# Top-capacity routed feed-forward and linear attention with seven-product block matrix multiplication

A Trainium2 kernel in Tile, and a series of changes to it. Each change is traced through the code, then its result is given.

The first part walks blocks of 512 rows: it normalises them into `xnd`, computes router logits, forms running key/value sums stored in `kvs`, and picks the rows of each expert through `lst`. The second part takes two groups of 1024 chosen rows and runs block matrix products, each as seven products of quarter matrices in the orders `ROWS` and `COLS`, with every operand held as a high and a low F32R part inside a `Unit`. Five quarter buffers in `raw` rotate between the left and right weights, tiles of tag `s4` hold gathered and turned rows, and two `ps` tiles accumulate in PSUM. Work is hung on steps `n` and on the phases of `PHASES`, and the last loop runs it in that order. `tc.manual_schedule` keeps PE, DVE, Activation and SP in written order there, while Tile inserts the semaphores and hands out slots.

## The inputs

The reference program's inputs, by name, type and shape:

~~~text
L0_attn_x: float32 [4, 1024, 1024]
L0_attn_Wq: float32 [1024, 1024]
L0_attn_bq: float32 [1024]
L0_attn_Wk: float32 [1024, 1024]
L0_attn_bk: float32 [1024]
L0_attn_Wv: float32 [1024, 1024]
L0_attn_bv: float32 [1024]
L0_attn_Wo: float32 [1024, 1024]
L0_attn_bo: float32 [1024]
L0_ffn_router_w: float32 [8, 1024]
L0_ffn_w1: float32 [4096, 1024]
L0_ffn_b1: float32 [4096]
L0_ffn_w2: float32 [1024, 4096]
L0_ffn_b2: float32 [1024]
~~~

## The kernel

This version passes the check below. Parts that the changes do not touch are left out, as marked.

~~~python
from contextlib import ExitStack
import concourse.bass as bass
import concourse.tile as tile
from concourse import mybir
from concourse._compat import with_exitstack
from concourse.masks import make_identity, make_upper_triangular
F32 = mybir.dt.float32
F32R = mybir.dt.float32r
BF16 = mybir.dt.bfloat16
I32 = mybir.dt.int32
AF = mybir.ActivationFunctionType
ALU = mybir.AluOpType
AX = mybir.AxisListType
PSUM = bass.MemoryType.PSUM
DRAM = bass.MemoryType.DRAM
P = 128
NT = 4096
D = 1024
NF = 4096
NE = 8
CAP = 256
NSEL = NE * CAP
HEAD = NSEL + CAP
L = 1024
BT = 512
NJ = BT // P
DC = D // P
NQ = 4
SQ = 32
NA = P // SQ
FQ = D // NA
NB = BT // SQ
KC = 2
NK = DC // KC
NC = NT // P
EPS = 1e-5
NXIN = 4
TP = 2 * BT
NP = NSEL // TP
AHEAD = 3
# ... lines 41 to 57 left out
):
    nc = tc.nc
    cp = ctx.enter_context(tc.tile_pool(name="const", bufs=1))
    dp = ctx.enter_context(tc.tile_pool(name="dp", bufs=1, space=DRAM))
    big = ctx.enter_context(tc.tile_pool(name="big", bufs=2))
    early = ctx.enter_context(tc.tile_pool(name="early", bufs=1))
    ht = early.tile([P, 4, BT], F32, name="ht")
    first = ctx.enter_context(ExitStack())
    gone = ctx.enter_context(ExitStack())
    kp = first.enter_context(tc.tile_pool(name="kp", bufs=1))
    wp = first.enter_context(tc.tile_pool(name="wp", bufs=AHEAD))
    tp = first.enter_context(tc.tile_pool(name="tp", bufs=2))
    xp = gone.enter_context(tc.tile_pool(name="xp", bufs=2, side="right"))
    wrp = gone.enter_context(tc.tile_pool(name="wrp", bufs=AHEAD, side="right"))
    trp = first.enter_context(tc.tile_pool(name="trp", bufs=2, space=PSUM))
    mmp = first.enter_context(tc.tile_pool(name="mmp", bufs=4, space=PSUM))
    xnd = dp.tile([nt, D], F32, name="xnd")
    kvs = dp.tile([nt, D], F32, name="kvs")
    lst = dp.tile([nt, 2], I32, name="lst")
    xtd = [dp.tile([7 * 2 * P, 4 * BT], F32, name=f"xtd_{p}") for p in range(NP)]
    ident = kp.tile([P, P], F32, name="ident")
    make_identity(nc, ident)
    tri = kp.tile([P, P], BF16, name="tri")
    make_upper_triangular(nc, tri, val=1.0, diag=True)
    ones_b = kp.tile([P, P], BF16, name="ones_b")
    nc.gpsimd.memset(ones_b, 1.0)
    ones = kp.tile([P, BT], F32, name="ones")
    nc.gpsimd.memset(ones, 1.0)
    mhalf = kp.tile([P, 1], F32, name="mhalf")
    nc.gpsimd.memset(mhalf, -0.5)
    acol = cp.tile([P, 1], F32, name="acol")
    for a in range(NA):
        nc.gpsimd.memset(acol[a * SQ : (a + 1) * SQ], float(a))
    ssum = kp.tile([2 * NE, NE], F32, name="ssum")
    nc.gpsimd.tensor_tensor(
        ssum, ident[: 2 * NE, 0:NE], ident[: 2 * NE, NE : 2 * NE], ALU.add
    )
    x0 = big.tile([P, 2, NJ, D], F32, tag="xt", name="x0")
    for j in range(NJ):
        nc.sync.dma_start(x0[:, 0, j], x[j * P : (j + 1) * P, :])
    lg = kp.tile([P, NE, NC], F32, name="lg")
    carry = kp.tile([P, 6 * DC], F32, name="carry")[:, :DC]
    def load_piece(src, n):
        wr = wrp.tile([P, DC, P], F32, tag="wr", name=f"wr_{n}")
        nc.sync.dma_start(wr, src)
        return wr
    def split_piece(pool, wr, n):
        ws = pool.tile([P, 2, DC, P], F32R, tag="ws", name=f"ws_{n}")
        split((ws[:, 0], ws[:, 1]), wr)
        return ws
    class Stream:
        def __init__(self, pool, ahead, srcs, name):
            self.pool, self.ahead, self.srcs, self.name = pool, ahead, srcs, name
            self.loaded, self.split, self.used = [], [], 0
        def load(self, upto):
            while len(self.loaded) < min(upto, len(self.srcs)):
                n = f"{self.name}{len(self.loaded)}"
                self.loaded.append(load_piece(self.srcs[len(self.loaded)], n))
        def prepare(self, upto):
            while len(self.split) < min(upto, len(self.srcs)):
                j = len(self.split)
                self.load(j + 1)
                self.split.append(split_piece(self.pool, self.loaded[j], f"{self.name}{j}"))
        def next(self, ahead=None):
            i = self.used
            self.used += 1
            self.prepare(i + (ahead or self.ahead))
            self.load(i + 2 * self.ahead - 1)
            return self.split[i]
    def products(ps, ws, mv, c0=0, c1=BT):
        for k in range(DC):
            nc.tensor.matmul(ps, ws[:, 0, k], mv[:, 0, k, c0:c1], start=k == 0, stop=False)
            nc.tensor.matmul(ps, ws[:, 0, k], mv[:, 1, k, c0:c1], start=False, stop=False)
            nc.tensor.matmul(ps, ws[:, 1, k], mv[:, 0, k, c0:c1], start=False, stop=k == DC - 1)
    def split(dst, src):
        nc.scalar.copy(dst[0], src)
        nc.vector.tensor_tensor(dst[1], src, dst[0].bitcast(F32), ALU.subtract)
    def apart(ins, group):
        tc.declare_no_dep(ins.ins, group=group, reason="rows of their own")
        tc.add_to_no_dep_group(group, ins.ins)
    tasks = []
    def put(items, at=0, every=1):
        for i, stages in enumerate(items):
            for k, stage in enumerate(stages, at + i * every):
                while len(tasks) <= k:
                    tasks.append([])
                if stage:
                    tasks[k].append(stage)
    def step():
        if tasks:
            for t in tasks.pop(0):
                t()
    def finish():
        while tasks:
            step()
    def moments(xin, n):
        st = tp.tile([P, 2, 6], F32, tag="st", name=f"st_{n}")
        for h in range(2):
            nc.vector.bn_stats(st[:, h], xin[:, h * 512 : (h + 1) * 512])
        mv = tp.tile([P, 2], F32, tag="mv", bufs=3, name=f"mv_{n}")
        nc.vector.bn_aggr(mv, st)
        ve = tp.tile([P, 1], F32, tag="ve", bufs=3, name=f"ve_{n}")
        nc.vector.tensor_scalar(ve, mv[:, 1:2], EPS, None, ALU.add)
        r = tp.tile([P, 1], F32, tag="r", bufs=3, name=f"r_{n}")
        nc.gpsimd.tensor_tensor(r, ve, mhalf, ALU.pow)
        return mv, ve, r
    def normed(xin, mv, ve, r, n, xn=None):
        t = tp.tile([P, 1], F32, tag="nt", name=f"nt_{n}")
# ... lines 166 to 168 left out
        if xn is None:
            xn = xp.tile([P, D], F32, tag="xn", name=f"xn_{n}")
        nc.vector.tensor_scalar(xn, xin, mv[:, 0:1], r, ALU.subtract, ALU.mult)
        return xn
    def by_quarter(rows_ap, r0, n, c0=0, w=FQ):
        return [
            rows_ap[r0 : r0 + n * SQ, a * FQ + c0 : a * FQ + c0 + w].rearrange(
                "(b j) f -> j b f", j=SQ
            )
            for a in range(NA)
        ]
    def part_of(t, a):
        return t[a * SQ : (a + 1) * SQ]
    in_order = [False]
    def in_turn(ins):
        if not in_order[0]:
            tc.keep_in_program_order(ins)
    def turned(dst, g):
        t = nc.vector.transpose(
            dst.rearrange("p c (b j) -> p b c j", j=SQ),
            g.rearrange("p (b c i) -> p b c i", b=NA, i=SQ),
        )
        in_turn(t)
    def columns(xt, c0, c1):
        w = xt.shape[-1]
        return slice(c0 % w, c0 % w + c1 - c0)
    def into_xt(xt, j, pt):
        cols = columns(xt, j * P, (j + 1) * P)
        split((xt[:, 0, :, cols], xt[:, 1, :, cols]), pt)
    def turn_rows(xt, j, g, n):
        pt = trp.tile([P, DC, P], F32, tag="tr", name=f"pt_{n}")
        turned(pt, g)
        into_xt(xt, j, pt)
    def by_chunk(t, order):
        return t.rearrange(f"p ({order} i) -> p a c i", a=NA, c=DC)
    def first_items(xt):
        def item(j):
            t = {}
            xj, nj = x0[:, 0, j], x0[:, 1, j]
            def stats():
                t["m"] = moments(xj, f"0_{j}")
            def turn():
                pt = trp.tile([P, DC, P], F32, tag="tr", name=f"pt_0_{j}")
                for c in range(DC):
                    nc.tensor.transpose(pt[:, c], nj[:, c * P : (c + 1) * P], ident)
                into_xt(xt, j, pt)
            def norm():
                normed(by_chunk(xj, "a c"), *t["m"], f"0_{j}", by_chunk(nj, "c a"))
            return stats, norm, turn
        return [item(j) for j in range(NJ)]
    def prep_item(xt, b, j, store):
# ... lines 220 to 222 left out
        def rows_in():
            t["x"] = xp.tile([P, D], F32, tag="xin", bufs=NXIN, name=f"xin_{n}")
            nc.sync.dma_start(t["x"], x[r0 : r0 + P, :])
        def stats():
            if store:
                nc.sync.dma_start(out[r0 : r0 + P, :], t["x"])
            t["m"] = moments(t["x"], n)
        def norm():
            t["n"] = normed(t["x"], *t["m"], n)
        def norm_out():
            nc.sync.dma_start(xnd[r0 : r0 + P, :], t["n"])
        def norm_in():
            g = xp.tile([P, D], F32, tag="xin", bufs=NXIN, name=f"xg_{n}")
            for a, src in enumerate(by_quarter(xnd, r0, NA)):
                nc.sync.dma_start(part_of(g, a).rearrange("p (b f) -> p b f", b=NA), src)
            t["g"] = g
# ... lines 239 to 242 left out
    def router(xt, b, j0, j1):
        w = (j1 - j0) * P
        cols = columns(xt, j0 * P, j1 * P)
        pl = mmp.tile([P, BT], F32, tag="mm", name=f"pl_{b}_{j0}")[:, :w]
# ... lines 247 to 252 left out
        lt = tp.tile([2 * NE, BT], F32, tag="t512", bufs=5, name=f"lt_{b}_{j0}")
        nc.scalar.copy(lt[:, :w], pl[: 2 * NE])
        def total():
            pr = mmp.tile([P, NJ, NE], F32, tag="mm", name=f"pr_{b}_{j0}")
# ... lines 257 to 263 left out
    def router_item(xt, b, j0=0, j1=NJ):
        t = {}
        def logits():
            t["total"] = router(xt, b, j0, j1)
        return [logits, lambda: t["total"]()]
    def put_block(xt, b, at, j0=0, j1=NJ, store=True):
        for j, k in zip(range(j0, j1), at):
            put([prep_item(xt, b, j, store)], k)
        put([router_item(xt, b, j0, j1)], at[j1 - j0 - 1] + 8)
    def elu1(ps, bcol, n, w):
        kb = tp.tile([P, BT], F32, tag="t512", bufs=5, name=f"kb_{n}")[:, :w]
        nc.scalar.activation(kb, ps, AF.Identity, bias=bcol)
        ex = tp.tile([P, BT], F32, tag="t512", bufs=5, name=f"ex_{n}")[:, :w]
# ... lines 277 to 281 left out
    stores = []
    def store_sums(**queue):
        while stores:
            stores.pop(0)(**queue)
    class Part:
        def __init__(self, xt, b, c0=0, c1=BT):
            self.xt, self.b, self.c0, self.c1 = xt, b, c0, c1
            self.w, self.r0 = c1 - c0, b * BT + c0
            self.x0 = columns(xt, c0, c1).start
            self.nb = self.w // SQ
        def chunk(self, e):
            self.n = f"{self.b}_{self.c0}_{e}"
            self.ps = [
                mmp.tile([P, BT], F32, tag="mm", name=f"p{a}_{self.n}")[:, : self.w]
                for a in "kv"
            ]
        def products(self, i, ws, c0=0, c1=None):
            c1 = self.w if c1 is None else c1
            products(self.ps[i][:, c0:c1], ws, self.xt, self.x0 + c0, self.x0 + c1)
        def keys(self, e):
            self.ph = elu1(self.ps[0], bk[:, e : e + 1], self.n, self.w)
        def sums(self, e, end=False):
            ph, w, r0 = self.ph, self.w, self.r0
            nc.vector.scalar_tensor_tensor(
                ph, self.ps[1], bv[:, e : e + 1], ph, ALU.add, ALU.mult
            )
            ks = tp.tile([P, BT], F32, tag="t512", bufs=5, name=f"ks_{self.n}")[:, :w]
            nc.vector.tensor_tensor_scan(
                ks, ones[:, :w], ph, 0.0 if r0 % L == 0 else carry[:, e : e + 1],
                ALU.mult, ALU.add,
            )
            nc.vector.tensor_copy(carry[:, e : e + 1], ks[:, w - 1 : w])
            h, c = divmod(e, DC // 2)
            if c == 0:
                tag, bufs, nb = ("ke", 1, self.nb) if end else ("kr", 2, NB)
                self.rows = kq.tile(
                    [P, nb, DC // 2, SQ], F32, tag=tag, bufs=bufs, name=f"kr_{self.n}"
                )
            nc.vector.transpose(
                self.rows[:, : self.nb, c], ks.rearrange("p (b j) -> p b j", j=SQ)
            )
            if c == DC // 2 - 1:
                def store(t=self.rows[:, : self.nb], queue=nc.scalar):
                    for a, dst in enumerate(by_quarter(kvs, r0, self.nb, h * FQ // 2, FQ // 2)):
                        queue.dma_start(dst, part_of(t, a).rearrange("p b c i -> p b (c i)"))
                stores.append(store)
# ... lines 328 to 357 left out
    def routing(rp, ncol):
        def t3(name, dt=F32):
            return rp.tile([P, NE, ncol], dt, name=f"{name}_{ncol}")
        def t2(name, dt=F32):
            return rp.tile([P, ncol], dt, name=f"{name}_{ncol}")
        def over_e(a):
            return a.rearrange("p e c -> p c e")
        def wide(a):
            return a.unsqueeze(1).to_broadcast([P, NE, ncol])
# ... lines 367 to 372 left out
        oh = rp.tile([P, NE, 2, ncol], BF16, name=f"oh_{ncol}")
        ohf = oh.rearrange("p e k c -> p (e k c)")
        keep_on = rp.tile([P, NE, 2 * ncol], F32, name=f"keep_on_{ncol}")
        rank = t3("rank")
        work = rp.tile([P, NE, 2, ncol], F32, name=f"work_{ncol}")
        row = rp.tile([P, ncol, 2], I32, name=f"row_{ncol}")
# ... lines 379 to 409 left out
        def places():
            pp = mmp.tile([P, 512], F32, tag="mm", name=f"pp_{ncol}")[:, :w]
            nc.tensor.matmul(pp, tri, ohf, start=True, stop=True)
            pa = mmp.tile([P, 512], F32, tag="mm", name=f"pa_{ncol}")[:, :w]
            nc.tensor.matmul(pa, ones_b, ohf, start=True, stop=True)
            cnt = rp.tile([P, NE], F32, name=f"cnt_{ncol}")
# ... lines 416 to 419 left out
            inc = rp.tile([P, w], F32, name=f"inc_{ncol}")
# ... lines 421 to 435 left out
        def slots():
            p2 = mmp.tile([P, 2, ncol], F32, tag="mm", name=f"p2_{ncol}")
# ... lines 438 to 461 left out
    def new_xt(n):
        return big.tile([P, 2, DC, BT], F32R, tag="xt", name=f"xt_{n}")
    class Slots:
        def __init__(self, s):
            self.s = s
            self.it = cp.tile([P, NJ, 2], I32, name=f"it_{s}")
            self.half = cp.tile([P, 2, NJ], I32, name=f"half_{s}")
            self.raw = cp.tile([P, NB, 1], I32, name=f"raw_{s}")
            self.at = cp.tile([P, NB, 1], I32, name=f"at_{s}")
            self.eighth = cp.tile([P, 2, NB], I32, name=f"eighth_{s}")
        def places(self):
# ... lines 473 to 482 left out
            )
        def load(self):
            rows_ap = lst[self.s * BT : (self.s + 1) * BT, :]
            in_turn(nc.gpsimd.dma_start(self.it, rows_ap.rearrange("(j p) w -> p j w", p=P)))
            for h in range(2):
                nc.gpsimd.tensor_scalar(
                    self.eighth[:, h], self.at[:, :, 0], 2.0, float(h), ALU.mult, ALU.add
                )
                nc.gpsimd.tensor_scalar(
                    self.half[:, h], self.it[:, :, 0], 2.0, float(h), ALU.mult, ALU.add
                )
        def weight(self, j):
            return self.it.bitcast(F32)[:, j, 1:2]
        def quarters(self, g, src, j):
            for b in range(NA):
                gather(
                    g[:, b * FQ : (b + 1) * FQ],
                    src.rearrange("n (a f) -> (n a) f", a=NA),
                    self.at[:, j * NA + b],
                )
        def eighths(self, g, src, h, j):
            for b in range(NA):
                gather(
                    g[:, b * P : (b + 1) * P],
                    src.rearrange("n (a h f) -> (n a h) f", a=NA, h=2),
                    self.eighth[:, h, j * NA + b : j * NA + b + 1],
                )
    def gather(dst, src, idx):
        in_turn(
            nc.gpsimd.indirect_dma_start(
                out=dst,
                out_offset=None,
                in_=src,
                in_offset=bass.IndirectOffsetOnAxis(ap=idx, axis=0),
            )
        )
    def xprep_items(p, buf):
        def item(j):
            g, v = {}, {}
            def fetch():
                for i in range(2):
                    g[i] = buf(f"g{p}_{j}_{i}")
                    slots[2 * p + i].quarters(g[i], xnd, j)
            def turn():
                for i in range(2):
                    r = buf(f"x{p}_{j}_{i}")
                    turned(r.rearrange("p (c t) -> p c t", c=DC), g[i])
                    v[0, i], v[1, i] = r[:, :BT], r[:, BT:]
            def out_of(i, src):
                o = buf(f"o{p}_{j}_{i}")
                oh = o.bitcast(F32R).rearrange("p (u h k t) -> h p u k t", u=2, h=2, k=2)
                split((oh[0], oh[1]), src.rearrange("p (u k t) -> p u k t", u=2, k=2))
                dst = xtd[p].rearrange("(i u p) (s t) -> i u p s t", i=7, u=2, s=4)[i - 1]
                for u, ou in enumerate(o.rearrange("p (u s t) -> u p s t", u=2, s=4)):
                    nc.gpsimd.dma_start(dst[u, :, :, j * P : (j + 1) * P], ou)
            def plain():
                out_of(1, v[0, 0])
                out_of(2, v[1, 0])
            def sums():
                t = buf(f"t{p}_{j}")
                v["t1"], v["t2"] = t[:, :BT], t[:, BT:]
                nc.vector.tensor_tensor(v["t1"], v[0, 1], v[0, 0], ALU.subtract)
                nc.vector.tensor_tensor(v["t2"], v[1, 1], v["t1"], ALU.subtract)
                out_of(6, v["t2"])
            def sums2():
                nc.vector.tensor_tensor(v[0, 1], v[1, 1], v[0, 1], ALU.subtract)
                nc.vector.tensor_tensor(v[1, 0], v[1, 0], v["t2"], ALU.subtract)
                out_of(7, v[0, 1])
                out_of(5, v["t1"])
            def rest():
                out_of(4, v[1, 0])
                out_of(3, v[1, 1])
            return fetch, turn, plain, sums, sums2, rest
        return [item(j) for j in range(NJ)]
    def kv_srcs(blocks):
        return [w[e] for _ in range(blocks) for e in range(DC) for w in (wk, wv)]
    nhead = nt // BT
    chead = nt % BT
    srcs = kv_srcs(nhead)
    stream = Stream(wp, AHEAD, srcs, "w")
    stream.load(2)
    bs = cp.tile([P, 3 * DC + NF // P], F32, name="bs")
    nc.sync.dma_start(bs, bias)
    bq, bk, bv = (bs[:, i * DC : (i + 1) * DC] for i in range(3))
    b1 = bs[:, 3 * DC :]
    rw_raw = kp.tile([P, DC, NE], F32, name="rw_raw")
    nc.sync.dma_start(rw_raw, rw)
    rws = kp.tile([P, DC, 2 * NE], F32R, name="rws")
    def store_x0():
        for j in range(NJ):
            nc.sync.dma_start(out[j * P : (j + 1) * P, :], x0[:, 0, j])
    def store_n0(j):
        xn = xp.tile([P, D], F32, tag="xn", name=f"n0_{j}")
        nc.vector.tensor_copy(by_chunk(xn, "a c"), by_chunk(x0[:, 1, j], "c a"))
        nc.sync.dma_start(xnd[j * P : (j + 1) * P, :], xn)
    order = {mybir.EngineType.PE, mybir.EngineType.DVE, mybir.EngineType.Activation}
    kq = first.enter_context(tc.tile_pool(name="kq", bufs=2))
    slots = [Slots(s) for s in range(NSEL // BT)]
    def chosen_items():
        def item(i, j):
            g = xp.tile([P, D], F32, tag="xin", bufs=NXIN, name=f"gx_{i}_{j}")
            def turn():
                turned(
                    work[:, 2 * i : 2 * i + 2, :, j * P : (j + 1) * P].rearrange(
                        "p h c t -> p (h c) t"
                    ),
                    g,
                )
            slots[i].quarters(g, xnd, j)
            return turn
        return [lambda i=i, j=j: item(i, j) for i in range(2) for j in range(NJ)]
    def chosen_sums():
        nc.vector.tensor_tensor(work[:, 2], work[:, 3], work[:, 2], ALU.subtract)
        nc.vector.tensor_tensor(ht, work[:, 2], work[:, 0], ALU.add)
    def left_quarter(dst, src, i, j):
        nc.sync.dma_start(
            dst.rearrange("p m (k f) -> p m k f", k=4),
            src[4 * i : 4 * i + 4, :, 4 * j : 4 * j + 4].rearrange("m p k f -> p m k f"),
        )
    later = {}
    uid = [0]
    def name(n):
        uid[0] += 1
        return f"{n}_{uid[0]}"
    class Unit:
        def __init__(self, side, i):
            pool = later["fu" if (i + 1) % 3 < 2 else "fp"]
            self.t = pool.tile(
                [P, 2, 2 * BT], F32R, tag=f"{side}{(i + 1) % 3}", name=name(side)
            )
        def cast(self, src):
            self.src = src
            shape = dict(a=src.shape[1])
            self.parts = [self.t[:, h].rearrange("p (a f) -> p a f", **shape) for h in range(2)]
            nc.scalar.copy(self.parts[0], src)
        def low(self):
            nc.vector.tensor_tensor(
                self.parts[1], self.src, self.parts[0].bitcast(F32), ALU.subtract
            )
    def by_chunks(t):
        return [t[:, 2 * u : 2 * u + 2] for u in range(2)]
    def by_blocks(t):
        return [t[:, :, u * 2 * P : (u + 1) * 2 * P] for u in range(2)]
    raw = [early.tile([P, 4, BT], F32, name=f"raw_{i}") for i in range(2)]
    begun = {"a": [], "b": []}
    def room_for_units():
        gone.close()
        later["fu"] = ctx.enter_context(
            tc.tile_pool(name="fu", bufs=1, side="right", reuse_waits="tile")
        )
    def first_units():
        for side, parts in (("a", by_blocks(raw[0])), ("b", by_chunks(work[:, 0]))):
            for u in range(2):
                begun[side].append(Unit(side, 2 + u))
                begun[side][u].cast(parts[u])
        for u in range(2):
            for side in "ab":
                begun[side][u].low()
    with tc.manual_schedule(engines=order), tc.tile_pool(name="rp", bufs=1) as rp:
# ... lines 642 to 649 left out
        def router_weights():
            split((rws[:, :, 0:NE], rws[:, :, NE : 2 * NE]), rw_raw)
        xh = None
        for b in range(nhead):
# ... lines 654 to 661 left out
            if b == nhead - 3 and chead:
                xh = kp.tile([P, 2, DC, BT // 2], F32R, name="xh")
                put_block(xh, nhead, (8, 10), 0, chead // P)
            if b == nhead - 2:
# ... lines 666 to 668 left out
                put([[route[4]]], at=16)
                put([[sl.places] for sl in slots[:2]], at=17)
            if b == nhead - 1:
                if chead:
# ... lines 673 to 679 left out
                work = big.tile([P, 4, NK, BT], F32, tag="xt", name="work")
                turns = []
                half = 2 // len(parts)
                put([[lambda f=f: turns.append(f())] for f in chosen_items()], at=10 // half)
                for at in (16, 18, 19, 20, 22, 23, 25, 26):
                    put([[lambda: turns.pop(0)()]], at=at // half)
                put([[chosen_sums]], at=27 // half)
                put([[sl.places] for sl in slots[2:]], at=28 // half)
                put([[sl.load] for sl in slots], at=28 // half)
                put([[lambda i=i: left_quarter(raw[i], w1, i, 0)] for i in range(2)])
            kv_block(parts, stream, list(turn[2:]) if b == 0 else [], b == nhead - 1)
            if b < nhead - 1:
                xt = nxt
        finish()
    store_sums(queue=nc.gpsimd)
    first.close()
    sp = ctx.enter_context(tc.tile_pool(name="sp", bufs=9, reuse_waits="tile"))
    sp.tile([P, 2 * P], F32, tag="room", bufs=1, name="room")
    fp = ctx.enter_context(tc.tile_pool(name="fp", bufs=1, reuse_waits="tile"))
    later["fp"] = fp
    fps = ctx.enter_context(tc.tile_pool(name="fps", bufs=2, space=PSUM, reuse_waits="tile"))
    bq1, nbq = (cp.tile([P, DC], F32, name=n) for n in ("bq1", "nbq"))
    nc.gpsimd.tensor_scalar(bq1, bq, 1.0, None, ALU.add)
    nc.gpsimd.tensor_scalar(nbq, bq, -1.0, None, ALU.mult)
    PHASES = ("load", "pre", "cast0", "evac", "low0", "add", "cast1", "low1", "post", "raw")
    hooks = {}
    plan = []
    def on(n, phase, f):
        hooks.setdefault((n, phase), []).append(f)
    def quarter(n, pool=fp):
        return pool.tile([P, 4, BT], F32, name=n)
    raw += [quarter(f"raw_{i}") for i in range(2, 5)]
    hid = big.tile([P, 4, NK, BT], F32, tag="xt", name="hid")
    hq = {(i, j): hid[:, 2 * i + j] for i in range(2) for j in range(2)}
    hq["t"] = ht
    yq = {(i, j): work[:, 2 * i + j] for i in range(2) for j in range(2)}
    yq[0] = quarter("y0")
    def small(n):
        return sp.tile([P, D], F32, tag="s4", name=name(n))
    def sub(dst, a, b):
        nc.vector.tensor_tensor(dst, a, b, ALU.subtract)
    def plus(dst, a, b):
        nc.vector.tensor_tensor(dst, a, b, ALU.add)
    def whole(t):
        return t.rearrange("p a f -> p (a f)")
    def of_chunks(t):
        v = t.rearrange("p h (k f) -> p h k f", k=2)
        return lambda h, k, m: v[:, h, k, m * P : (m + 1) * P]
    def of_blocks(t):
        v = t.rearrange("p h (m k f) -> p h m k f", m=4, k=2)
        return lambda h, k, m: v[:, h, m, k]
    def all_chunks(t):
        v = t.rearrange("p h (k f) -> p h k f", k=2)
        return lambda h, k: v[:, h, k]
    def built(n, side, src, halves, view):
        units = plan_at(n)[side]
        plan_at(n)[side + "view"] = view
        if n == 1:
            units.update(enumerate(begun[side]))
            return
        for u in range(2):
            def cast(u=u):
                x = Unit(side, 2 * n + u)
                x.cast(halves(src())[u])
                units[u] = x
            on(n - 1, f"cast{u}", cast)
            on(n - 1, f"low{u}", lambda u=u: units[u].low())
    def fetched(n, p, i):
        units = plan_at(n)["b"]
        def load():
            src = tokens(p, i)
            for u in range(2):
                x = units[u] = Unit("b", 2 * n + u)
                nc.sync.dma_start(flat(x), src[u])
        on(n - 1, "load", load)
        plan_at(n)["bview"] = all_chunks
    def tokens(p, i):
        return xtd[p].rearrange("(i u p) f -> i u p f", i=7, u=2)[i - 1]
    def flat(x):
        return x.t.bitcast(F32).rearrange("p h f -> p (h f)")
    def plan_at(n):
        while len(plan) < n:
            plan.append({"a": {}, "b": {}})
        return plan[n - 1]
    def multiply(n):
        s = plan_at(n)
        if s["first"]:
            s["ps"][0] = fps.tile([P, 4, BT], F32, tag="ps", bufs=2, name=name("ps"))
# ... lines 768 to 771 left out
        for u, m in order_of:
            a, b = s["aview"](s["a"][u].t), s["bview"](s["b"][u].t)
            for k in range(2):
                for i, (h, l) in enumerate(((0, 0), (0, 1), (1, 0))):
                    nc.tensor.matmul(
                        ps[:, m],
# ... lines 778 to 783 left out
    ROWS = (1, 6, 2, 7, 5, 4, 3)
    COLS = (1, 2, 6, 5, 7, 3, 4)
    def chains(n0, order, groups):
        where = {i: [None] for g in groups for i in g[:1]}
        for g in groups:
            for i in g:
                k = order.index(i)
                plan_at(n0 + 1 + k).update(first=i == g[0], ps=where[g[0]])
    def left_weights(n0, src, view=None):
        q = dict(zip(((0, 0), (1, 0), (1, 1), "t", (0, 1)), raw))
        raw[:] = (q[k] for k in ((0, 0), "t", (1, 0), (1, 1), (0, 1)))
        def load(*keys):
            for key in keys:
                left_quarter(q[key], src, *key)
        if n0:
            on(n0 - 4, "raw", lambda: load((0, 0)))
            on(n0 - 3, "raw", lambda: load((1, 0)))
        on(max(n0 - 2, -1), "raw", lambda: load((1, 1)))
        on(n0 - 1, "raw", lambda: load((0, 1)))
        on(n0, "add", lambda: sub(q["t"], q[0, 0], q[1, 0]))
        on(n0 + 1, "pre", lambda: plus(q[1, 0], q[1, 0], q[1, 1]))
        on(n0 + 1, "pre", lambda: sub(q[0, 0], q[1, 0], q[0, 0]))
        on(n0 + 3, "add", lambda: sub(q[0, 1], q[0, 1], q[0, 0]))
        for k, key in enumerate(((0, 0), (0, 0), (0, 1), "t", (1, 0), (1, 1), (0, 1))):
            built(n0 + 1 + k, "a", lambda key=key: q[key], by_blocks, of_blocks)
    def right_weights(n0, src, ahead=0):
        q = dict(zip(((0, 0), (0, 1), (1, 1), "t", (1, 0)), raw))
        raw[:] = (q[k] for k in ("t", (0, 1), (0, 0), (1, 1), (1, 0)))
        def load(*keys):
            for i, j in keys:
                nc.sync.dma_start(
                    q[i, j].rearrange("p (a k) f -> p a (k f)", a=2),
                    src[j, 2 * i : 2 * i + 2].rearrange("a p k f -> p a (k f)"),
                )
        on(n0 - 4, "raw", lambda: load((0, 0), (0, 1)))
        on(n0 - 3, "raw", lambda: load((1, 1)))
        on(n0 - 1, "raw", lambda: load((1, 0)))
        def t1():
            sub(q["t"], q[0, 1], q[0, 0])
            sub(q[0, 1], q[1, 1], q[0, 1])
        on(n0 - 1 - ahead, "post" if ahead else "add", t1)
        on(n0, "post", lambda: sub(q[0, 0], q[1, 1], q["t"]))
        on(n0 + 5, "add", lambda: sub(q[1, 0], q[1, 0], q[0, 0]))
        for k, key in enumerate(((0, 0), (1, 0), (0, 0), "t", (0, 1), (1, 1), (1, 0))):
            built(n0 + 1 + k, "b", lambda key=key: q[key], by_chunks, all_chunks)
    def left_tokens(n0, h):
        on(n0 + 1, "post", lambda: plus(h["t"], h[0, 1], h[1, 1]))
        on(n0 + 2, "pre", lambda: sub(h[0, 1], h[0, 0], h[0, 1]))
        on(n0 + 2, "pre", lambda: sub(h[0, 0], h["t"], h[0, 0]))
        on(n0 + 4, "add", lambda: sub(h[1, 0], h[1, 0], h[0, 0]))
        for k, key in enumerate(((0, 0), (1, 0), (0, 0), "t", (0, 1), (1, 0), (1, 1))):
            built(n0 + 1 + k, "a", lambda key=key: h[key], by_chunks, of_chunks)
    def right_tokens(n0, p):
# ... lines 837 to 845 left out
        for k, i in enumerate(ROWS):
            built(1 + k, "b", lambda i=i: t2 if i == 6 else x[keys[i]], by_chunks, all_chunks)
            def keep(k=k, i=i):
                for u in range(2):
                    nc.sync.dma_start(tokens(p, i)[u], flat(plan_at(1 + k)["b"][u]))
            on(k + 1, "raw", keep)
    def features(n0, p, src, act, then=None):
        h = dict(hq)
        left_weights(n0, src)
        right_tokens(n0, p)
        chains(n0, ROWS, ((1, 2), (6, 7, 4), (5, 3)))
        ps = {k: plan_at(n0 + k)["ps"] for k in range(1, 8)}
        def e1():
            nc.scalar.copy(whole(h[1, 0]), whole(ps[1][0]))
        def more(k, key, base):
            plus(h[key], ps[k][0], h[base])
        def c11():
            act(h[0, 0], ps[3][0], 0, 0)
        def last(k, key, base):
            more(k, key, base)
            act(h[key], h[key], *key)
        if then:
            for k, key, src in (
                (4, (0, 0), ps[3]), (6, (1, 1), None), (7, (1, 0), None), (8, (0, 1), None)
            ):
                on(
                    n0 + k, "add" if src else "post",
                    lambda key=key, src=src: then(h[key], src[0] if src else h[key], *key),
                )
        on(n0 + 2, "evac", e1)
        on(n0 + 3, "evac", lambda: more(2, (0, 1), (1, 0)))
        on(n0 + 4, "evac", c11)
        on(n0 + 5, "evac", lambda: more(4, (1, 1), (1, 0)))
        on(n0 + 6, "evac", lambda: last(5, (1, 1), (1, 1)))
        on(n0 + 7, "evac", lambda: last(6, (1, 0), (1, 0)))
        on(n0 + 8, "evac", lambda: last(7, (0, 1), (0, 1)))
        return h
    def over_blocks(row):
        return row.unsqueeze(1).to_broadcast([P, 4, BT])
    def hidden(n0, p, s):
        def act(dst, src, i, j):
            for m in range(4):
                fc = s * DC + i * 4 + m
                nc.scalar.activation(dst[:, m], src[:, m], AF.Gelu, bias=b1[:, fc : fc + 1])
        return features(n0, p, w1[s * DC : (s + 1) * DC], act)
    def outputs(n0, h, src, ahead=0):
        left_tokens(n0, h)
        right_weights(n0, src, ahead)
        chains(n0, COLS, ((1,), (2,), (6, 7, 4), (5, 3)))
        return {k: plan_at(n0 + k)["ps"] for k in range(1, 8)}
    def ffn_out(n0, h, s, y):
        ps = outputs(n0, h, w2[s])
        new = list(yq) if s == 0 else []
        def first(k, key, j):
            new.remove(key)
            if j is None:
                nc.scalar.copy(whole(y[key]), whole(ps[k][0]))
            else:
                plus(y[key], ps[k][0], over_blocks(y["b"][:, j * BT : (j + 1) * BT]))
        def add(k, key, j):
            if key in new:
                first(k, key, j)
            else:
                plus(y[key], ps[k][0], y[key])
        if s == 0:
            def row():
                y["b"] = small("b2")
                nc.gpsimd.dma_start(y["b"], rows[0:1, :].broadcast_to([P, D]))
            on(n0, "load", row)
        for k, key, j in (
            (1, 0, None), (2, (0, 0), 0), (3, (0, 1), 1), (4, (1, 1), 1), (5, (1, 1), 1),
            (6, (0, 1), 1), (7, (1, 0), 0),
        ):
            on(n0 + k + 1, "evac", lambda k=k, key=key, j=j: add(k, key, j))
    def queries(n0, p):
        kvt = {}
        def fetch(i, j):
            g = kvt["g", i, j] = [small("gk") for _ in range(2)]
            for jj in range(4):
                slots[2 * p + j].eighths(
                    g[jj // 2][:, jj % 2 * BT : (jj % 2 + 1) * BT], kvs, i, jj
                )
        def turn(i, j):
            t = kvt[i, j] = []
            for half in range(2):
                t.append(small("kv"))
                for jj in range(2):
                    turned(
                        t[half].rearrange("p (c f) -> p c f", c=4)[:, :, jj * P : (jj + 1) * P],
                        kvt["g", i, j][half][:, jj * BT : (jj + 1) * BT],
                    )
        def act(dst, src, i, j):
            if dst is src:
                r = [small("ex") for _ in range(2)]
                r = [r[m // 2][:, m % 2 * BT : (m % 2 + 1) * BT] for m in range(4)]
            else:
                r = [dst[:, m] for m in range(4)]
            kvt["r", i, j] = r
            for m in range(4):
                e = 4 * i + m
                nc.scalar.activation(r[m], src[:, m], AF.Relu, bias=nbq[:, e : e + 1], scale=-1.0)
                nc.scalar.activation(r[m], r[m], AF.Exp, scale=-1.0)
        def then(dst, src, i, j):
            for m in range(4):
                e = 4 * i + m
                nc.vector.scalar_tensor_tensor(
                    dst[:, m], src[:, m], bq1[:, e : e + 1], kvt["r", i, j][m], ALU.add, ALU.max
                )
            for half in range(2):
                c = dst[:, :, half * 2 * P : (half + 1) * 2 * P]
                nc.vector.scalar_tensor_tensor(
                    c, c, (D // 16) ** -0.5,
                    kvt[i, j][half].rearrange("p (c f) -> p c f", c=4), ALU.mult, ALU.mult,
                )
        h = features(n0, p, wq, act, then)
        for k, d, key in (
            (-14, 2, (0, 0)), (-12, 2, (1, 1)), (-6, 3, (1, 0)), (1, 2, (0, 1))
        ):
            on(n0 + k, "load", lambda key=key: fetch(*key))
            on(n0 + k + d, "post", lambda key=key: turn(*key))
        return h
    def finals(n0, y, p):
        def total(key):
            plus(y[key], y[key], y[0])
        for k, key in ((2, (0, 0)), (2, (1, 1)), (2, (0, 1)), (4, (1, 0))):
            on(n0 + k, "add", lambda key=key: total(key))
        def silu(key):
            for m in range(4):
                nc.scalar.activation(
                    y[key][:, m], y[key][:, m], AF.Silu, scale=slots[2 * p + key[0]].weight(m)
                )
        for k, key in ((2, (0, 0)), (2, (1, 1)), (3, (0, 1)), (3, (1, 0))):
            on(n0 + 7 + k, "post", lambda key=key: silu(key))
    def result(n0, h, y, p):
        ps = outputs(n0, h, wo[0], 1)
        c = {}
        def row():
            c["b"] = small("bo")
            nc.gpsimd.dma_start(c["b"], rows[1:2, :].broadcast_to([P, D]))
        on(n0, "load", row)
        def pair(t):
            return [x.rearrange("p (m f) -> p m f", m=2) for x in t]
        def e1():
            c[1] = pair([small("e1") for _ in range(2)])
            for half in range(2):
                src = ps[1][0][:, 2 * half : 2 * half + 2]
                plus(c[1][half], src, c["b"][:, BT:].unsqueeze(1).to_broadcast([P, 2, BT]))
            c[0] = y[0]
            plus(c[0], ps[1][0], over_blocks(c["b"][:, :BT]))
        def done(key, parts):
            i, j = key
            for m in range(4):
                src = parts(m)
                apart(
                    nc.gpsimd.indirect_dma_start(
                        out=out.rearrange("n (a f) -> (n a) f", a=2),
                        out_offset=bass.IndirectOffsetOnAxis(
                            ap=slots[2 * p + i].half[:, j, m : m + 1], axis=0
                        ),
                        in_=src,
                        in_offset=None,
                        compute_op=ALU.add,
                    ),
# ... lines 1009 to 1017 left out
        def more(k, key):
            c[key] = h["t" if key == (0, 1) else (0, 1)]
            for half in range(2):
                v = slice(2 * half, 2 * half + 2)
                plus(c[key][:, v], ps[k][0][:, v], c[1][half])
        def last(k, key, base):
            rows_of = range(4) if n0 + k == len(plan) else [slice(0, 4)]
            for v in rows_of:
                plus(c[base][:, v], ps[k][0][:, v], c[base][:, v])
                nc.vector.tensor_tensor(c[base][:, v], c[base][:, v], y[key][:, v], ALU.mult)
            done(key, lambda m: c[base][:, m])
# ... lines 1029 to 1034 left out
        on(n0 + 8, "evac", lambda: last(7, (1, 0), 0))
    n0 = 0
    for p in range(NP):
        y = dict(yq)
        if p + 1 < NP:
            prep = xprep_items(p + 1, small)
            for j, (s, at) in enumerate(
                ((s, at) for s in (1, 2) for at in ((0, 2, 2, 2, 3, 4), (2, 4, 4, 5, 5, 6)))
            ):
                for k, (d, f) in enumerate(zip(at, prep[j])):
                    on(n0 + 14 * s + d, "post" if k else "load", f)
        for s in range(NQ):
            h = hidden(n0, p, s)
            ffn_out(n0 + 7, h, s, y)
            n0 += 14
# ... lines 1050 to 1054 left out
    with tc.manual_schedule(engines=order | {mybir.EngineType.SP}):
        for n in range(-4, n0 + 2):
            if 1 <= n <= n0:
                multiply(n)
            for phase in PHASES:
                for f in hooks.pop((n, phase), []):
                    f()
        assert not hooks
@with_exitstack
def kernel_body(ctx: ExitStack, tc: tile.TileContext, *args: bass.AP):
    nc = tc.nc
    ip = ctx.enter_context(tc.tile_pool(name="ip", bufs=1))
    leasti = ip.tile([P, 1], I32, name="leasti")
# ... lines 1068 to 1071 left out
_INS = ["x", "wq", "wk", "wv", "w1", "w2", "wo", "rw", "bias", "rows"]
def _laid_out(**a):
    import numpy as np
    def pieces(w):
        o = w.shape[0]
        w = w.reshape(o // P, P, NA, DC, SQ).transpose(0, 2, 4, 3, 1)
        return np.ascontiguousarray(w).reshape(o // P, P, DC, P)
    def columns(b):
        return b.reshape(-1, P).T
    def row_pieces(w):
        o, i = w.shape
        w = w.T.reshape(i // D, NK, KC, P, 2, D // 2)
        return np.ascontiguousarray(w.transpose(0, 4, 1, 3, 2, 5)).reshape(
            i // D, 2, NK, P, DC, P
        )
# ... lines 1087 to 1105 left out
def kernel(**inputs):
# ... lines 1107 to 1111 left out
    args = [
        nc.dram_tensor(
# ... lines 1114 to 1117 left out
    out = nc.dram_tensor("out_0", (NT, D), F32, kind="ExternalOutput").ap()
# ... lines 1119 to 1123 left out
~~~

## The check

Each version is built for the chip and then run in the instruction-level simulator with its race detector on. The run must end, and the outputs must be finite and agree with the reference within bounds. A version can fail by a data race (a PSUM bank conflict among them), a semaphore race, a deadlock, NaN or inf, wrong values, a read of memory that it has not written, or a refusal by the build. The simulator fills memory that was never written with NaN and refuses most reads of bytes that still belong to an earlier tile. Tile gives a tile its slot at its first write; tiles of one tag take their slots in the order in which the code first writes them, while other ready work may be reordered; a deadlock over slots is found when the kernel is built.

## Change 1, to the kernel above

This one passes the check and is taken as given; a later change starts from it.

~~~diff
--- before.py
+++ after.py
@@ -594,10 +594,11 @@
     def chosen_sums():
         nc.vector.tensor_tensor(work[:, 2], work[:, 3], work[:, 2], ALU.subtract)
         nc.vector.tensor_tensor(ht, work[:, 2], work[:, 0], ALU.add)
-    def left_quarter(dst, src, i, j):
-        nc.sync.dma_start(
+    def left_quarter(dst, src, i, j, queue=nc.sync, **how):
+        queue.dma_start(
             dst.rearrange("p m (k f) -> p m k f", k=4),
             src[4 * i : 4 * i + 4, :, 4 * j : 4 * j + 4].rearrange("m p k f -> p m k f"),
+            **how,
         )
     later = {}
     uid = [0]
~~~

## Change 2, on top of change 1

This one passes the check and is taken as given; some later changes start from it.

~~~diff
--- before.py
+++ after.py
@@ -694,10 +694,14 @@
         finish()
     store_sums(queue=nc.gpsimd)
     first.close()
-    sp = ctx.enter_context(tc.tile_pool(name="sp", bufs=9, reuse_waits="tile"))
-    sp.tile([P, 2 * P], F32, tag="room", bufs=1, name="room")
     fp = ctx.enter_context(tc.tile_pool(name="fp", bufs=1, reuse_waits="tile"))
     later["fp"] = fp
+    fp.tile([P, 2 * P], F32, name="room")
+    brow = fp.tile([P, D], F32, name="brow")
+    later.update(
+        (f"{side}2", fp.tile([P, 2, 2 * BT], F32R, tag=f"{side}2", name=f"{side}2"))
+        for side in "ab"
+    )
     fps = ctx.enter_context(tc.tile_pool(name="fps", bufs=2, space=PSUM, reuse_waits="tile"))
     bq1, nbq = (cp.tile([P, DC], F32, name=n) for n in ("bq1", "nbq"))
     nc.gpsimd.tensor_scalar(bq1, bq, 1.0, None, ALU.add)
@@ -709,12 +713,15 @@
         hooks.setdefault((n, phase), []).append(f)
     def quarter(n, pool=fp):
         return pool.tile([P, 4, BT], F32, name=n)
-    raw += [quarter(f"raw_{i}") for i in range(2, 5)]
+    y0 = quarter("y0")
+    last_raw = quarter("raw_4")
+    raw += [quarter(f"raw_{i}") for i in range(2, 4)] + [last_raw]
+    sp = ctx.enter_context(tc.tile_pool(name="sp", bufs=8, reuse_waits="tile"))
     hid = big.tile([P, 4, NK, BT], F32, tag="xt", name="hid")
     hq = {(i, j): hid[:, 2 * i + j] for i in range(2) for j in range(2)}
     hq["t"] = ht
     yq = {(i, j): work[:, 2 * i + j] for i in range(2) for j in range(2)}
-    yq[0] = quarter("y0")
+    yq[0] = y0
     def small(n):
         return sp.tile([P, D], F32, tag="s4", name=name(n))
     def sub(dst, a, b):
@@ -792,20 +799,24 @@
                 plan_at(n0 + 1 + k).update(first=i == g[0], ps=where[g[0]])
     def left_weights(n0, src, view=None):
         q = dict(zip(((0, 0), (1, 0), (1, 1), "t", (0, 1)), raw))
-        raw[:] = (q[k] for k in ((0, 0), "t", (1, 0), (1, 1), (0, 1)))
+        raw[:] = (q[k] for k in ((0, 0), (1, 0), "t", (1, 1), (0, 1)))
         def load(*keys):
             for key in keys:
                 left_quarter(q[key], src, *key)
         if n0:
             on(n0 - 4, "raw", lambda: load((0, 0)))
             on(n0 - 3, "raw", lambda: load((1, 0)))
-        on(max(n0 - 2, -1), "raw", lambda: load((1, 1)))
+        on(n0 - 2, "raw", lambda: left_quarter(q["t"], src, 1, 0))
+        on(
+            n0 - 1, "load",
+            lambda: left_quarter(q["t"], src, 1, 1, nc.gpsimd, accum_op=ALU.add),
+        )
         on(n0 - 1, "raw", lambda: load((0, 1)))
-        on(n0, "add", lambda: sub(q["t"], q[0, 0], q[1, 0]))
-        on(n0 + 1, "pre", lambda: plus(q[1, 0], q[1, 0], q[1, 1]))
-        on(n0 + 1, "pre", lambda: sub(q[0, 0], q[1, 0], q[0, 0]))
+        on(n0, "raw", lambda: load((1, 1)))
+        on(n0, "add", lambda: sub(q[1, 0], q[0, 0], q[1, 0]))
+        on(n0 + 1, "pre", lambda: sub(q[0, 0], q["t"], q[0, 0]))
         on(n0 + 3, "add", lambda: sub(q[0, 1], q[0, 1], q[0, 0]))
-        for k, key in enumerate(((0, 0), (0, 0), (0, 1), "t", (1, 0), (1, 1), (0, 1))):
+        for k, key in enumerate(((0, 0), (0, 0), (0, 1), (1, 0), "t", (1, 1), (0, 1))):
             built(n0 + 1 + k, "a", lambda key=key: q[key], by_blocks, of_blocks)
     def right_weights(n0, src, ahead=0):
         q = dict(zip(((0, 0), (0, 1), (1, 1), "t", (1, 0)), raw))
@@ -910,7 +921,7 @@
                 plus(y[key], ps[k][0], y[key])
         if s == 0:
             def row():
-                y["b"] = small("b2")
+                y["b"] = brow
                 nc.gpsimd.dma_start(y["b"], rows[0:1, :].broadcast_to([P, D]))
             on(n0, "load", row)
         for k, key, j in (
@@ -960,7 +971,7 @@
                 )
         h = features(n0, p, wq, act, then)
         for k, d, key in (
-            (-14, 2, (0, 0)), (-12, 2, (1, 1)), (-6, 3, (1, 0)), (1, 2, (0, 1))
+            (-14, 2, (0, 0)), (-12, 2, (1, 1)), (-6, 3, (1, 0)), (1, 3, (0, 1))
         ):
             on(n0 + k, "load", lambda key=key: fetch(*key))
             on(n0 + k + d, "post", lambda key=key: turn(*key))
@@ -981,7 +992,7 @@
         ps = outputs(n0, h, wo[0], 1)
         c = {}
         def row():
-            c["b"] = small("bo")
+            c["b"] = brow
             nc.gpsimd.dma_start(c["b"], rows[1:2, :].broadcast_to([P, D]))
         on(n0, "load", row)
         def pair(t):
~~~

## Change 3, on top of change 2

~~~diff
--- before.py
+++ after.py
@@ -698,10 +698,7 @@
     later["fp"] = fp
     fp.tile([P, 2 * P], F32, name="room")
     brow = fp.tile([P, D], F32, name="brow")
-    later.update(
-        (f"{side}2", fp.tile([P, 2, 2 * BT], F32R, tag=f"{side}2", name=f"{side}2"))
-        for side in "ab"
-    )
+    spare = [fp.tile([P, 2, 2 * BT], F32R, tag=f"{side}2", name=f"{side}2") for side in "ab"]
     fps = ctx.enter_context(tc.tile_pool(name="fps", bufs=2, space=PSUM, reuse_waits="tile"))
     bq1, nbq = (cp.tile([P, DC], F32, name=n) for n in ("bq1", "nbq"))
     nc.gpsimd.tensor_scalar(bq1, bq, 1.0, None, ALU.add)
@@ -971,7 +968,7 @@
                 )
         h = features(n0, p, wq, act, then)
         for k, d, key in (
-            (-14, 2, (0, 0)), (-12, 2, (1, 1)), (-6, 3, (1, 0)), (1, 3, (0, 1))
+            (-14, 2, (0, 0)), (-12, 2, (1, 1)), (-6, 3, (1, 0)), (1, 2, (0, 1))
         ):
             on(n0 + k, "load", lambda key=key: fetch(*key))
             on(n0 + k + d, "post", lambda key=key: turn(*key))
~~~

This change keeps the two preallocated unit tiles in a list `spare` instead of in `later`, and runs the `turn` of quarter `(0, 1)` in `queries` one step earlier. Two things are to be checked: whether nothing reads the `a2` and `b2` entries removed from `later`, and whether that `turn` gets its `kv` slots among eight without waiting for a later instruction of its own engine.

`Unit.__init__`, in the version this starts from, computes `pool = later["fu" if (i + 1) % 3 < 2 else "fp"]` and creates its tile from that pool. Its lookups use the keys `fu` and `fp`. The kernel above passes without any key `a2` or `b2`, so the lines inherited from it do not need them. Moving the two tiles to `spare` takes nothing away, and without a first write they occupy no slot.

The tuple `(1, 2, (0, 1))` fetches at `n0 + 1` and turns at `n0 + 3` "post". By then the fetch holds two `gk` tiles, and the earlier turns hold two `kv` each for `(0, 0)`, `(1, 1)` and `(1, 0)`. That is 2 + 6 = 8, and `sp` has eight.

`turn` asks for another `kv` before its first `nc.vector.transpose`. The `gk` tiles go free only after these transposes have read them. The `(0, 0)` pair goes free after `then` at `n0 + 4` "add", the other pairs at `n0 + 6` and `n0 + 7`. `then` runs on DVE, which `manual_schedule` keeps in written order, so it cannot pass the blocked transpose. The transpose waits for a slot that only later work of its own engine frees.

Verdict: it deadlocks.

Result: the version deadlocked.

~~~text
DeadlockException: Deadlock detected!
Tile kv_333_8250 (needed by I-8251, InstStreamTranspose from kernel.py::187) is waiting for a slot of tag 's4' of pool 'sp' (bufs=8); all of that tag's slots are held by gk_320_8069, gk_321_8070, kv_256_7186, kv_257_7189, kv_266_7316, kv_267_7319, kv_303_7822, kv_304_7825.
Tile ps_339_8332 (needed by I-8333, InstMatmult from kernel.py::781) is waiting for a slot of tag 'ps' of pool 'fps' (bufs=2); all of that tag's slots are held by ps_317_8016, ps_324_8127.
Tile a_343_8389 (needed by I-8390, InstTensorCopy from kernel.py::618) is waiting for a slot of tag 'a0' of pool 'fu' (bufs=1); all of that tag's slots are held by a_337_8310.
If the tiles on a line above must be live at the same time, raise bufs= for their tag or give some of them another tag.
  line 1128, in kernel: with tile.TileContext(nc) as tc:
~~~

## Change 4, to the kernel above

~~~diff
--- before.py
+++ after.py
@@ -708,12 +708,18 @@
         hooks.setdefault((n, phase), []).append(f)
     def quarter(n, pool=fp):
         return pool.tile([P, 4, BT], F32, name=n)
-    raw += [quarter(f"raw_{i}") for i in range(2, 5)]
+    y0 = quarter("y0")
+    last_raw = quarter("raw_4")
+    raw += [quarter(f"raw_{i}") for i in range(2, 4)] + [last_raw]
+    sp = ctx.enter_context(tc.tile_pool(name="sp", bufs=8, reuse_waits="tile"))
     hid = big.tile([P, 4, NK, BT], F32, tag="xt", name="hid")
     hq = {(i, j): hid[:, 2 * i + j] for i in range(2) for j in range(2)}
     hq["t"] = ht
     yq = {(i, j): work[:, 2 * i + j] for i in range(2) for j in range(2)}
-    yq[0] = quarter("y0")
+    yq[0] = y0
+    def one(n):
+        t = later.pop("row", None)
+        return fp.tile([P, D], F32, tag="row", name=name(n)) if t is None else t
     def small(n):
         return sp.tile([P, D], F32, tag="s4", name=name(n))
     def sub(dst, a, b):
~~~

This change creates `y0` and `raw_4` earlier, rebinds `sp` to a second pool of eight buffers opened after `fp`, and defines a helper `one` without calling it. Two things are to be checked: whether the tags that `fp` gains after the second `sp` opens still get space, and whether the `s4` tiles alive at once in `queries` and elsewhere fit eight slots.

`fp` gains `a2` and `b2` only when `Unit` asks for them, after the second `sp` is open. The kernel above does the same with its pools in the other order: `sp` opens before `fp`, and `s4` is first requested by `small` later on, and that kernel passes. `small` reads `sp` when called, so `s4` now belongs to the second pool and the first keeps only `room`. Eight tiles of 4 KiB replace nine. Space is not the trouble.

In `queries`, the turns at `n0 - 12`, `n0 - 10` and `n0 - 3` each leave two `kv` tiles live, six in all. The fetch at `n0 + 1` adds two `gk`. At `n0 + 3` "post" the turn of `(0, 1)` meets eight taken slots of eight.

Its first transpose needs a `kv` slot. The `gk` pair is read only by these transposes. The `(0, 0)` pair is last read by `then` at `n0 + 4` "add", and the other pairs at `n0 + 6` and `n0 + 7`. `then` is DVE work, DVE keeps written order, and the blocked transpose is ahead of it. No slot can ever come free.

Verdict: it deadlocks.

Result: the version deadlocked.

~~~text
DeadlockException: Deadlock detected!
Tile kv_334_8246 (needed by I-8247, InstStreamTranspose from kernel.py::187) is waiting for a slot of tag 's4' of pool 'sp' (bufs=8); all of that tag's slots are held by gk_321_8064, gk_322_8065, kv_257_7183, kv_258_7186, kv_267_7313, kv_268_7316, kv_304_7819, kv_305_7822.
Tile ps_340_8328 (needed by I-8329, InstMatmult from kernel.py::782) is waiting for a slot of tag 'ps' of pool 'fps' (bufs=2); all of that tag's slots are held by ps_318_8011, ps_325_8123.
Tile a_344_8385 (needed by I-8386, InstTensorCopy from kernel.py::617) is waiting for a slot of tag 'a0' of pool 'fu' (bufs=1); all of that tag's slots are held by a_338_8306.
If the tiles on a line above must be live at the same time, raise bufs= for their tag or give some of them another tag.
  line 1125, in kernel: with tile.TileContext(nc) as tc:
~~~

## Change 5, on top of change 2

~~~diff
--- before.py
+++ after.py
@@ -74,7 +74,7 @@
     xnd = dp.tile([nt, D], F32, name="xnd")
     kvs = dp.tile([nt, D], F32, name="kvs")
     lst = dp.tile([nt, 2], I32, name="lst")
-    xtd = [dp.tile([7 * 2 * P, 4 * BT], F32, name=f"xtd_{p}") for p in range(NP)]
+    xtd = [dp.tile([7 * P, 2 * 4 * BT], F32, name=f"xtd_{p}") for p in range(NP)]
     ident = kp.tile([P, P], F32, name="ident")
     make_identity(nc, ident)
     tri = kp.tile([P, P], BF16, name="tri")
@@ -532,27 +532,28 @@
                 o = buf(f"o{p}_{j}_{i}")
                 oh = o.bitcast(F32R).rearrange("p (u h k t) -> h p u k t", u=2, h=2, k=2)
                 split((oh[0], oh[1]), src.rearrange("p (u k t) -> p u k t", u=2, k=2))
-                dst = xtd[p].rearrange("(i u p) (s t) -> i u p s t", i=7, u=2, s=4)[i - 1]
-                for u, ou in enumerate(o.rearrange("p (u s t) -> u p s t", u=2, s=4)):
-                    nc.gpsimd.dma_start(dst[u, :, :, j * P : (j + 1) * P], ou)
-            def plain():
-                out_of(1, v[0, 0])
-                out_of(2, v[1, 0])
+                dst = xtd[p].rearrange("(i p) (s t) -> i p s t", i=7, s=8)[i - 1]
+                nc.gpsimd.dma_start(
+                    dst[:, :, j * P : (j + 1) * P], o.rearrange("p (s t) -> p s t", s=8)
+                )
+            def plain(i):
+                out_of(i, v[i - 1, 0])
             def sums():
-                t = buf(f"t{p}_{j}")
+                t = one(f"t{p}_{j}")
                 v["t1"], v["t2"] = t[:, :BT], t[:, BT:]
                 nc.vector.tensor_tensor(v["t1"], v[0, 1], v[0, 0], ALU.subtract)
                 nc.vector.tensor_tensor(v["t2"], v[1, 1], v["t1"], ALU.subtract)
                 out_of(6, v["t2"])
-            def sums2():
+            def sum7():
                 nc.vector.tensor_tensor(v[0, 1], v[1, 1], v[0, 1], ALU.subtract)
+                out_of(7, v[0, 1])
+            def sum4():
                 nc.vector.tensor_tensor(v[1, 0], v[1, 0], v["t2"], ALU.subtract)
-                out_of(7, v[0, 1])
-                out_of(5, v["t1"])
-            def rest():
                 out_of(4, v[1, 0])
-                out_of(3, v[1, 1])
-            return fetch, turn, plain, sums, sums2, rest
+            return (
+                fetch, turn, lambda: plain(1), lambda: plain(2), sums, sum7,
+                lambda: out_of(5, v["t1"]), sum4, lambda: out_of(3, v[1, 1]),
+            )
         return [item(j) for j in range(NJ)]
     def kv_srcs(blocks):
         return [w[e] for _ in range(blocks) for e in range(DC) for w in (wk, wv)]
@@ -607,10 +608,12 @@
         return f"{n}_{uid[0]}"
     class Unit:
         def __init__(self, side, i):
-            pool = later["fu" if (i + 1) % 3 < 2 else "fp"]
-            self.t = pool.tile(
-                [P, 2, 2 * BT], F32R, tag=f"{side}{(i + 1) % 3}", name=name(side)
-            )
+            place = (i + 1) % 3
+            tag = f"{side}{place}"
+            self.t = later.pop(tag, None)
+            if self.t is None:
+                pool = later["fu" if place < 2 else "fp"]
+                self.t = pool.tile([P, 2, 2 * BT], F32R, tag=tag, name=name(side))
         def cast(self, src):
             self.src = src
             shape = dict(a=src.shape[1])
@@ -692,12 +695,12 @@
             if b < nhead - 1:
                 xt = nxt
         finish()
-    store_sums(queue=nc.gpsimd)
+    store_sums()
     first.close()
     fp = ctx.enter_context(tc.tile_pool(name="fp", bufs=1, reuse_waits="tile"))
     later["fp"] = fp
     fp.tile([P, 2 * P], F32, name="room")
-    brow = fp.tile([P, D], F32, name="brow")
+    later["row"] = fp.tile([P, D], F32, tag="row", name="row")
     later.update(
         (f"{side}2", fp.tile([P, 2, 2 * BT], F32R, tag=f"{side}2", name=f"{side}2"))
         for side in "ab"
@@ -722,6 +725,9 @@
     hq["t"] = ht
     yq = {(i, j): work[:, 2 * i + j] for i in range(2) for j in range(2)}
     yq[0] = y0
+    def one(n):
+        t = later.pop("row", None)
+        return fp.tile([P, D], F32, tag="row", name=name(n)) if t is None else t
     def small(n):
         return sp.tile([P, D], F32, tag="s4", name=name(n))
     def sub(dst, a, b):
@@ -762,7 +768,7 @@
         on(n - 1, "load", load)
         plan_at(n)["bview"] = all_chunks
     def tokens(p, i):
-        return xtd[p].rearrange("(i u p) f -> i u p f", i=7, u=2)[i - 1]
+        return xtd[p].rearrange("(i p) (u f) -> i u p f", i=7, u=2)[i - 1]
     def flat(x):
         return x.t.bitcast(F32).rearrange("p h f -> p (h f)")
     def plan_at(n):
@@ -798,7 +804,7 @@
                 k = order.index(i)
                 plan_at(n0 + 1 + k).update(first=i == g[0], ps=where[g[0]])
     def left_weights(n0, src, view=None):
-        q = dict(zip(((0, 0), (1, 0), (1, 1), "t", (0, 1)), raw))
+        q = dict(zip(((0, 0), (1, 0), "t", (1, 1), (0, 1)), raw))
         raw[:] = (q[k] for k in ((0, 0), (1, 0), "t", (1, 1), (0, 1)))
         def load(*keys):
             for key in keys:
@@ -921,7 +927,7 @@
                 plus(y[key], ps[k][0], y[key])
         if s == 0:
             def row():
-                y["b"] = brow
+                y["b"] = one("b2")
                 nc.gpsimd.dma_start(y["b"], rows[0:1, :].broadcast_to([P, D]))
             on(n0, "load", row)
         for k, key, j in (
@@ -992,7 +998,7 @@
         ps = outputs(n0, h, wo[0], 1)
         c = {}
         def row():
-            c["b"] = brow
+            c["b"] = small("bo")
             nc.gpsimd.dma_start(c["b"], rows[1:2, :].broadcast_to([P, D]))
         on(n0, "load", row)
         def pair(t):
~~~

This change lays out `xtd` with both halves in one row, splits `xprep_items` into nine stages, lets `Unit` take preallocated tiles, and serves `b2` and the `t` tiles from one `row` slot. Two things are to be checked: whether the `at` tuples schedule every stage that `xprep_items` returns, and whether each `row` tile is finished with before the next is first written.

`xprep_items` now returns nine stages: `fetch`, `turn`, `plain(1)`, `plain(2)`, `sums`, `sum7`, the store of block 5, `sum4` and the store of block 3. The loop that hangs them up still uses `(0, 2, 2, 2, 3, 4)` and `(2, 4, 4, 5, 5, 6)`, six entries each, and `zip(at, prep[j])` stops at the shorter. For every `j` the last three stages are dropped. `xtd[1]` receives blocks 1, 2, 6 and 7, while 5, 4 and 3 are never written.

The first `row` tile is `b2`, loaded at step 7 and last read at step 15 "evac". The `t` tiles are written at steps 17, 19, 31 and 33, and each is last read by `out_of(6, v["t2"])` in its own hook. The next `b2` comes at step 63 or later. One slot suffices.

The fault is met when the second group's products run. `ROWS` takes 1, 6, 2 and 7 first, which are valid. Then `fetched` loads `src[u]` of `tokens(p, i)` for block 5. That half of 128 by 2048 elements has no writer, so every element is the simulator's NaN.

Verdict: it produces NaN or inf.

Result: the version produced NaN or inf.

~~~text
NonfiniteError: xtd_1_96 has 262144 nan elements, 100%
~~~
